# A change to a kernel

A Trainium2 kernel in raw Bass. Each change is traced through the code before it is run; then its result is given, and at the end why.

## The kernel

This version passes the check below. Parts that the changes do not touch are left out, as marked.

~~~python
from contextlib import ExitStack
import numpy as np
import concourse.bass as bass
from concourse import mybir
F32 = mybir.dt.float32
BF16 = mybir.dt.bfloat16
F32R = mybir.dt.float32r
ALU = mybir.AluOpType
ACT = mybir.ActivationFunctionType
AX = mybir.AxisListType
P = 128
B, T, D, H = 8, 512, 256, 16
HD = D // H
TT = T // P
KT = D // P
HT = P // HD
NT = B * TT
S = 1601
SC = -(-S // P)
EPS = 1e-5
def widths(total, step):
    return [min(step, total - i) for i in range(0, total, step)]
# ... lines 23 to 37 stand in the diff
            return ctx.enter_context(nc.sbuf_tensor(name, shape, dt))
        def sem(name):
            return ctx.enter_context(nc.semaphore(name))
        ps = ctx.enter_context(nc.psum_tensor("r_ps", [P, 8, 512], F32))
        ident = sb("r_ident", [P, P])
        decay = sb("r_decay", [P, H, P])
        qdecay = sb("r_qdecay", [P, KT, P])
        kscale = sb("r_kscale", [P, D])
        headmask = sb("r_headmask", [P, HPAIR])
        blockmask = sb("r_blockmask", [P, P])
        chunkdecay = sb("r_chunkdecay", [P, KT])
        meanw = sb("r_meanw", [P, P])
        wqkv = sb("r_wqkv", [P, KT, 3 * D])
        w_parts = [sb(f"r_w{part}", [P, KT, 3 * D], F32R) for part in ("_rounded", "_rest")]
        past = sb("r_past", [P, KT, HD])
        gw = sb("r_gw", [P, KT])
        gb = sb("r_gb", [P, KT])
# ... lines 55 to 69 stand in the diff
        rbst = sb("r_rbst", [P, TT, 6])
        rmv = sb("r_rmv", [P, 2])
        rs2 = sb("r_rs2", [P, 2])
        gs2 = sb("r_gs2", [P, 2])
        var = sb("r_var", [P, TT])
# ... lines 75 to 80 left out
        y = sb("r_y", [P, KT, T])
        x_loaded, consts = sem("x_loaded"), sem("r_consts")
        filled, drained_v, drained_a = sem("r_filled"), sem("r_drained_v"), sem("r_drained_a")
        rounded, chunk_stats = sem("r_rounded"), sem("r_chunk_stats")
        var_ready, std_ready = sem("var_ready"), sem("std_ready")
        xn_ready, past_ready = sem("xn_ready"), sem("past_ready")
        q_wide, q_decayed = sem("q_wide"), sem("q_decayed")
        stats_ready, stats_filled = sem("stats_ready"), sem("stats_filled")
        affine_ready, y_ready, y_filled = sem("affine_ready"), sem("y_ready"), sem("y_filled")
        x1_ready, vz_zero = sem("x1_ready"), sem("vz_zero")
        ident_loaded = sem("ident_loaded")
# ... lines 92 to 106 stand in the diff
            sp.dma_start(x_all[:, 0:TT, :], io["x"][0].rearrange("(n p) d -> p n d", p=P)).then_inc(x_loaded, 16)
            sp.dma_start(ident[:], io["ident"]).then_inc(ident_loaded, 16)
            sp.dma_start(wqkv[:], io["wqkv"].rearrange("(k p) n -> p k n", p=P)).then_inc(rw_loaded, 16)
            for t, name in ((kscale, "kscale"), (qdecay, "qdecay"), (headmask, "headmask"),
                            (blockmask, "blockmask"), (chunkdecay, "chunkdecay"), (meanw, "meanw"),
                            (decay, "decay"), (past, "past"), (gw, "gw"), (gb, "gb")):
                sp.dma_start(t[:], io[name]).then_inc(consts, 16)
            for b in range(1, B):
                sp.wait_ge(x_loaded, 16 * b)
                sp.dma_start(x_all[:, b * TT:(b + 1) * TT, :],
                             io["x"][b].rearrange("(n p) d -> p n d", p=P)).then_inc(x_loaded, 16)
            cross_inputs.load(sp, io)
        @block.tensor
# ... lines 120 to 128 stand in the diff
                        for f in range(KT):
                            m = pe.transpose(ps[:, Y_BANKS[half], t * D + f * P:t * D + (f + 1) * P],
                                             y[:, f, (2 * half + t) * P:(2 * half + t + 1) * P], ident[:])
                    m.then_inc(y_filled, 1)
# ... lines 133 to 142 stand in the diff
            def product(out_, lhs, rhs):
                for n, (l, r) in enumerate(SPLIT_PASSES):
                    for kk in range(KT):
# ... lines 146 to 303 stand in the diff
                nc.gpsimd.tensor_tensor(pool_carrier[:], ga[:], gbm[:], ALU.add)
                for f in range(KT):
# ... lines 306 to 328 stand in the diff
                    ins = nc.vector.bn_aggr(lmv[:, t, :], bst[:, t, :])
                link(ins)
                nc.vector.tensor_scalar(var[:], lmv[:, :, 1], EPS, None, ALU.add).then_inc(var_ready, 1)
# ... lines 332 to 360 stand in the diff
                nc.vector.scalar_tensor_tensor(out=rs2[:, 1:2], in0=rmv[:, 0:1], scalar=rmv[:, 0:1],
                                               in1=rmv[:, 1:2], op0=ALU.mult, op1=ALU.add).then_inc(stats_ready, 1)
            def batch_variance(b):
                dve.wait_ge(stats_filled, b + 1)
                link(nc.vector.tensor_copy(gs2[:], ps[:, R_BANKS, 0:2]))
# ... lines 366 to 451 stand in the diff
            for f in range(KT):
                ins = nc.vector.scalar_tensor_tensor(out=past_bd[:, f, :].rearrange("p (h e) -> p h e", h=HT),
                                                     in0=past_h[:, f], scalar=float(D), in1=mask_h[:, f],
# ... lines 455 to 474 stand in the diff
QPARTS = [0, 1, 0]
NB = len(KPARTS)
XR = NB * HD
MR = 2
ROWS = 64
PAIRS = GH // 2
FULL = S // 512
TAIL_AT = FULL * 512 - 1
TAIL = S - TAIL_AT
W_BANKS = 4
S_BANKS = 3
PIECE = 256
K_COLS = [(i * PIECE, w) for i, w in enumerate(widths(S, PIECE))]
Q_COLS = [(i * PIECE, w) for i, w in enumerate(widths(T, PIECE))]
NQ, NK = len(Q_COLS), len(K_COLS)
# ... lines 490 to 494 left out
BY_ACT = ("xnT", "q", "k", "v", "shift", "oT")
def maxima_items(g):
    out = []
    for pair in range(PAIRS):
        out += [("max", g, pair, half, t, i) for t in range(TT) for i in range(FULL) for half in range(2)]
        out += [("tails", g, pair, half) for half in range(2)]
# ... lines 501 to 507 left out
def pieces_of(prev, following):
    at = [[[] for _ in range(SC)] for _ in range(G)]
    def spread(g, chunks, items):
        for c, item in zip(chunks, items):
# ... lines 512 to 527 left out
def work_of(prev, following):
    first = [[[] for _ in range(SC)] for _ in range(G)]
    second = [[[] for _ in range(SC)] for _ in range(G)]
# ... lines 531 to 559 left out
def drains(items, by_act):
    return sum((item[0] in BY_ACT) == by_act for item in items)
PLANS = [work_of(b > 0, b < B - 1) for b in range(B)]
# ... lines 563 to 576 left out
def split_no(b, kind, f, i):
    if b == 0:
        ahead = {"q": NK + f * NQ, "k": f * (NK + KT * NQ)}
    else:
        ahead = {"q": f * NQ, "k": KT * NQ + f * NK}
    return b * SPLITS + ahead[kind] + i
class Stats:
    def __init__(self, nc, ctx):
        self.bst = ctx.enter_context(nc.sbuf_tensor("f_bst", [P, NT, 6], F32))
        self.mv = ctx.enter_context(nc.sbuf_tensor("f_mv", [P, NT, 2], F32))
        self.rows = (B - 1) * TT
class CrossInputs:
    def __init__(self, nc, ctx):
        def sb(name, shape):
            return ctx.enter_context(nc.sbuf_tensor(name, shape, F32))
        def sem(name):
            return ctx.enter_context(nc.semaphore(name))
        self.ident = sb("x_ident", [P, P])
# ... lines 595 to 599 left out
        self.probs = sb("x_probs", [P, 2 * GH, T])
# ... lines 601 to 611 left out
    def preset(self, pool):
        pool.memset(self.zero[:], 0.0).then_inc(self.zero_set, 1)
        pool.memset(self.ones(), 1.0).then_inc(self.ones_set, 1)
        for v in self.vst:
            pool.memset(v[:], 1.0).then_inc(self.vst_set, 1)
    def load_ctx(self, sp, io, b):
        sp.dma_start(self.ctxT[:], io["ctxT"][b].rearrange("(k p) c -> p k c", p=P)).then_inc(self.ctx_loaded, 16)
def cross_attention(nc, x_all, ln2, io, given, stats):
    with ExitStack() as ctx:
        def sb(name, shape, dt=F32):
            return ctx.enter_context(nc.sbuf_tensor(name, shape, dt))
        def sem(name):
            return ctx.enter_context(nc.semaphore(name))
        ps = ctx.enter_context(nc.psum_tensor("x_ps", [P, 8, 512], F32))
        PV, WORK = S_BANKS, S_BANKS + 1
        ident, ctxT = given.ident, given.ctxT
# ... lines 628 to 635 left out
        vst, probs, zero, ones = given.vst, given.probs, given.zero, given.ones()
# ... lines 637 to 641 left out
        xn, xnT = o_all, oT
# ... lines 643 to 650 left out
        filled, drained_v, drained_a = sem("w_filled"), sem("w_drained_v"), sem("w_drained_a")
# ... lines 652 to 662 left out
        def split(engine, ops, dst, n, count, w):
            engine.wait_ge(drained_a, count)
            whole = rest[:, n % WHOLE, 0:w]
            ops.tensor_tensor(dst(0), whole, zero[:].broadcast_to([P, w]), ALU.add).then_inc(split_step, 1)
            engine.wait_ge(split_step, n + 1)
            ops.tensor_tensor(dst(1), whole, dst(0), ALU.subtract).then_inc(split_done, 1)
            engine.wait_ge(split_done, n + 1)
        def split_q(engine, ops, b, f, i, count):
            if b:
                engine.wait_ge(q_spilled, b * 16)
            c, w = Q_COLS[i]
            split(engine, ops, lambda j: qp[:, f, j, c:c + w], split_no(b, "q", f, i), count, w)
        def split_k(engine, ops, b, f, i, count):
            c, w = K_COLS[i]
            if f:
                engine.wait_ge(k_spilled[0], b * 16 + 16)
            elif b:
                engine.wait_ge(k_spilled[1], b * 16)
# ... lines 681 to 683 left out
        def _(sp):
# ... lines 685 to 691 left out
            def load_group(b, g, which="qk"):
# ... lines 693 to 698 left out
                for name, dst, src, parts in (("q", qst[g], q_dram, QPARTS), ("k", kst[g], k_dram, KPARTS)):
                    for half in range(2 if name in which else 0):
                        for n, part in enumerate(parts):
                            at = half * ROWS + n * HD
                            rows = src[b, f, part, lo:lo + GH * HD, :].rearrange("(j h d) c -> h d j c", h=2, d=HD)
                            sp.dma_start(dst[at:at + HD, :, :].bitcast(F32), rows[half]).then_inc(kq_loaded[g], 16)
            def attended(b, g):
                sp.wait_ge(s_filled, GH * (b * CHUNKS + (g + 1) * SC))
            def load_shift(g, count):
                sp.wait_ge(drained_a, count)
# ... lines 709 to 726 left out
            for b in range(B):
                following = b < B - 1
                if following:
                    sp.wait_ge(drained_a, done(b - 1, ("v", SC - 1)))
                    if b == 0:
                        sp.wait_ge(drained_a, done(LEADER, ("k", KT - 1, NK - 1)))
# ... lines 733 to 749 left out
        def _(pe):
            pe.wait_ge(consts, 16 * NCONST)
            def tail(o, g, pair, half, t):
                rows = slice(half * ROWS, half * ROWS + XR)
                return pe.matmul(o[:, t * TAIL:(t + 1) * TAIL], qst[g][rows, pair, t * P:(t + 1) * P],
                                 kst[g][rows, pair, TAIL_AT:S], start=True, stop=True)
            def fill(b, n, g=0):
                item = STREAM[n]
                kind = item[0]
                if n >= W_BANKS:
                    pe.wait_ge(drained_a if STREAM[n - W_BANKS][0] in BY_ACT else drained_v, NTH[n - W_BANKS])
# ... lines 761 to 765 left out
                elif kind == "q":
                    _, f, i = item
                    pe.wait_ge(drained_a, done(b, ("xnT", 1)))
# ... lines 769 to 772 left out
                elif kind == "k":
                    _, f, i = item
# ... lines 775 to 786 left out
                elif kind == "max":
                    _, mg, pair, half, t, i = item
                    if (pair, half, t, i) == (0, 0, 0, 0):
                        pe.wait_ge(kq_loaded[mg], KQ * (1 if b < 0 else b + 1 + (mg <= g)))
                    rows = slice(half * ROWS, half * ROWS + XR)
                    m = pe.matmul(o, qst[mg][rows, pair, t * P:(t + 1) * P], kst[mg][rows, pair, i * 512:(i + 1) * 512],
                                  start=True, stop=True)
                elif kind == "tails":
                    _, mg, pair, half = item
                    if half == 0:
                        return
                    before = ps[:, WORK + (n - 1) % W_BANKS, :]
# ... lines 799 to 801 left out
                    m0.then_inc(filled, 1)
                elif kind == "shift":
                    pe.wait_ge(drained_v, done(b, ("tails", item[1], PAIRS - 1, 1)))
# ... lines 805 to 812 left out
                elif kind == "oT":
                    pe.wait_ge(drained_v, done(b, ("norm", G - 1)))
# ... lines 815 to 817 left out
                elif kind == "wo":
                    pe.wait_ge(drained_a, done(b, ("oT", 1)))
# ... lines 820 to 825 left out
            def values(b, g, q):
                if q == 0:
                    if b or g:
                        pe.wait_ge(pv_evac, b * G + g)
                    else:
                        pe.wait_ge(pv_zeroed, 1)
                    pe.wait_ge(v_ready, b * 2 * G + 2 * (g + 1))
                x = b * CHUNKS + g * SC + q
                pe.wait_ge(exp_done, GH * (x + 1))
                w = min(P, S - q * P)
                for j in range(GH):
                    slot = (GH * x + issued(j)) % (2 * GH)
                    m = pe.matmul(ps[32 * j:32 * j + HD + 1, PV, :], vst[g][0:w, q, j, :],
                                  probs[0:w, slot, :], start=q == 0, stop=q == SC - 1)
                m.then_inc(pv_used, 1)
            def issued(j):
                return 2 * (j // 2) + (1 - j % 2)
            def scores(b, g, c, pair):
                w = min(P, S - c * P)
                for h in (1, 0):
                    n = GH * (b * CHUNKS + g * SC + c) + issued(2 * pair + h)
                    if n >= S_BANKS:
                        pe.wait_ge(exp_done, n - S_BANKS + 1)
                    rows = slice(h * ROWS, h * ROWS + XR + MR)
                    pe.matmul(ps[0:w, n % S_BANKS, :], kst[g][rows, pair, c * P:c * P + w],
                              qst[g][rows, pair, :], start=True, stop=True).then_inc(s_filled, 1)
            def woven(b, g, c, pair, n, some):
                ahead = len(some) - 1 if some and all(item[0] == "max" for item in some) else 0
# ... lines 854 to 996 left out
            def link(ins):
                steps[0] += 1
                ins.then_inc(link_x, 1)
                dve.wait_ge(link_x, steps[0])
            def normalise(b):
                for t in range(TT):
                    row = b * TT + t
                    ins = nc.vector.tensor_scalar(xn[:, t, :], x_all[:, row, :], ln2[:, row, 0:1], ln2[:, row, 1:2],
                                                  ALU.subtract, ALU.mult)
                ins.then_inc(xn_ready, 1)
# ... lines 1007 to 1109 left out
        def sb(name, shape, dt=F32):
            return ctx.enter_context(nc.sbuf_tensor(name, shape, dt))
        def sem(name):
            return ctx.enter_context(nc.semaphore(name))
        ps = ctx.enter_context(nc.psum_tensor("f_ps", [P, 8, 512], F32))
        GATE, UP, SMALL, DOWN, MISC = 0, 2, 3, 4, 6
        RANK_AT, IDS_AT, SUMS_AT = 128, 288, 400
        ident = sb("f_ident", [P, P])
# ... lines 1118 to 1130 left out
        bst, mv = stats.bst, stats.mv
# ... lines 1132 to 1134 left out
        xn = sb("f_xn", [P, NT, D])
        xnT = sb("f_xnT", [P, KT, NT * P])
        logitsT = sb("f_logitsT", [P, T])
        logits = sb("f_logits", [P, NT, E])
        score = sb("f_score", [P, NT, E])
# ... lines 1140 to 1142 left out
        second = sb("f_second", [P, NT, E])
# ... lines 1144 to 1150 left out
        index = sb("f_index", [P, NT * TOPK], mybir.dt.uint32)
# ... lines 1152 to 1177 left out
        var_ready, std_ready, xn_ready = sem("f_var"), sem("f_std_ready"), sem("f_xn_ready")
# ... lines 1179 to 1403 left out
            def root(n):
                act.wait_ge(var_ready, n + 1)
                nc.scalar.activation(std[:, ROOTS[n]], mv[:, ROOTS[n], 1], ACT.Sqrt).then_inc(std_ready, 1)
# ... lines 1407 to 1497 left out
            def link(ins):
                steps[0] += 1
                ins.then_inc(link_f, 1)
                dve.wait_ge(link_f, steps[0])
# ... lines 1502 to 1516 left out
            def normalise(n):
                for t in range(n * TT, (n + 1) * TT):
                    ins = nc.vector.tensor_scalar(xn[:, t, :], x_all[:, t, :], mv[:, t, 0:1], rstd[:, t:t + 1],
                                                  ALU.subtract, ALU.mult)
                ins.then_inc(xn_ready, 1)
# ... lines 1522 to 1607 left out
            def keep_second(h):
                half = slice(h * HTILES, (h + 1) * HTILES)
                nc.vector.tensor_tensor(second[:, half, :], slot[:], slot_top[:].unsqueeze(2).broadcast_to([P, HTILES, E]),
                                        ALU.is_equal)
                link(nc.vector.tensor_tensor(
                    passed[:], etiles[1][0:1, E:].unsqueeze(1).broadcast_to([1, XTILES, E]),
                    tile_no[0:1, :].unsqueeze(2).broadcast_to([1, XTILES, E]), ALU.is_le))
                link(nc.vector.tensor_reduce(out=tile_e[:], in_=passed[:], axis=AX.X, op=ALU.add))
                nc.vector.tensor_scalar(expert_of[:, h, :], tile_e[:], E - 1.0, float(P), ALU.min,
                                        ALU.mult).then_inc(tiles_ready, 1)
# ... lines 1618 to 1726 left out
        x_all = ctx.enter_context(nc.sbuf_tensor("x_all", [P, NT, D], F32))
        ln2 = ctx.enter_context(nc.sbuf_tensor("ln2", [P, NT, 2], F32))
        stats = Stats(nc, ctx)
        rows = Rows(nc)
# ... lines 1731 to 1749 left out
    decay = np.where(diff[:, None, :] >= 0, gamma[None, :, None] ** np.maximum(diff, 0)[:, None, :].astype(f), 0)
    hs = head[:, None] + HT * np.arange(KT)[None, :]
    qdecay = gamma[hs][:, :, None] ** i[None, None, :].astype(f)
    kscale = np.repeat(gamma[None, :] ** (P - i)[:, None].astype(f), HD, axis=1)
# ... lines 1754 to 1810 left out
~~~

## The check

Each version is built for the chip and then run in the instruction-level simulator with its race detector on. The run must end, and the outputs must be finite and agree with the reference within bounds. A version can fail by a data race, a semaphore race, a deadlock, NaN or inf, wrong values, a read of memory that it has not written, or a refusal by the build. The simulator fills memory that was never written with NaN and refuses most reads of bytes that still belong to an earlier tile.

## Change 1, to the kernel above

~~~diff
--- before.py
+++ after.py
@@ -23,15 +23,26 @@
 R_BANKS = 6
 SPLIT_PASSES = ((1, 0), (0, 1), (0, 0))
 Y_BANKS = (7, 6)
-R_ITEMS = ("q", "q", "k", "k") + ("v",) * 4 + ("score",) * 8 + ("state", "state", "out") + 2 * (
-    ("score",) * 4 + ("state", "state", "out")) + ("xnT", "xnT", "out")
-R_LAST = R_ITEMS[:-3] + R_ITEMS[-1:]
+HPAIR = 2
 R_BY_ACT = ("q", "k", "out")
-R_LINKS = 17
-HPAIR = 2
-def r_drains(by_act, upto=None, items=R_ITEMS):
-    return sum((kind in R_BY_ACT) == by_act for kind in items[:upto])
-R_ACT, R_VEC = r_drains(True), r_drains(False)
+def r_items(b):
+    def score(c):
+        return [("score", b, c, i) for i in range(TT)]
+    def state(c):
+        return [("state", b, c, f) for f in range(KT)]
+    def ahead(kind):
+        return [(kind, b + 1, f) for f in range(KT)] if b < B - 1 else []
+    out = [[("out", b, c)] for c in range(TT)]
+    return ([("v", b, c) for c in range(TT)] + score(0) + score(1) + ahead("xnT") + state(0) + out[0] + score(2) + ahead("q")
+            + state(1) + out[1] + score(3) + ahead("k") + state(2) + out[2] + out[3])
+R_STREAM = [(kind, 0, f) for kind in ("xnT", "q", "k") for f in range(KT)] + [item for b in range(B) for item in r_items(b)]
+R_AT = {item: n for n, item in enumerate(R_STREAM)}
+R_NTH = [sum((item[0] in R_BY_ACT) == (last[0] in R_BY_ACT) for item in R_STREAM[:n + 1])
+         for n, last in enumerate(R_STREAM)]
+R_ROOTS = [("norm", 0)] + [root for b in range(B) for root in (
+    [("norm", b + 1)] * (b < B - 1) + [("batch", b - 1), ("second", b - 1)] * (b > 0))] + [("batch", B - 1), ("second", B - 1)]
+def root_no(kind, b):
+    return R_ROOTS.index((kind, b)) + 1
 def retention(nc, x_all, ln2, io, cross_inputs):
     with ExitStack() as ctx:
         def sb(name, shape, dt=F32):
@@ -55,15 +66,15 @@
         past_bd = sb("r_past_bd", [P, KT, P])
         xn = sb("r_xn", [P, TT, D])
         xnT = [sb(f"r_xnT{part}", [P, KT, T], F32R) for part in ("_rounded", "_rest")]
-        qT = sb("r_qT", [P, KT, T])
-        qwide = sb("r_qwide", [P, KT, HPAIR, T])
+        qT = [sb(f"r_qT{i}", [P, KT, T]) for i in range(2)]
+        qwide = [sb(f"r_qwide{i}", [P, KT, HPAIR, T]) for i in range(2)]
         qg = sb("r_qg", [P, KT, T])
-        kT = sb("r_kT", [P, KT, T])
+        kT = [sb(f"r_kT{i}", [P, KT, T]) for i in range(2)]
         kd = sb("r_kd", [P, TT, D])
         vz = sb("r_vz", [P, TT, H // 2, 4, HD])
         probs = sb("r_probs", [P, 2, H, P])
         state = sb("r_state", [P, TT, KT, P])
-        stmp = sb("r_stmp", [P, P])
+        stmp = sb("r_stmp", [P, KT, P])
         rT = sb("r_rT", [P, TT, KT, P])
         bst = sb("r_bst", [P, TT, 6])
         lmv = sb("r_lmv", [P, TT, 2])
@@ -92,15 +103,12 @@
         rw_loaded, rw_rounded, rw_split = sem("rw_loaded"), sem("rw_rounded"), sem("rw_split")
         link_r = sem("r_link")
         NCONST = 10
-        def wait_drained(engine, b, upto):
-            by_act = R_ITEMS[upto - 1] in R_BY_ACT
-            n = r_drains(by_act, upto if upto > 0 else len(R_ITEMS) + upto)
-            if upto <= 0:
-                n -= R_ACT if by_act else R_VEC
-            if by_act:
-                engine.wait_ge(drained_a, b * R_ACT + n)
-            else:
-                engine.wait_ge(drained_v, b * R_VEC + (KT + n))
+        def wait_drained(engine, item):
+            n = R_AT[item]
+            engine.wait_ge(drained_a if item[0] in R_BY_ACT else drained_v, R_NTH[n])
+        def read(engine, *item):
+            engine.wait_ge(filled, R_AT[item] + 1)
+            return ps[:, R_AT[item] % R_BANKS, :]
         block = ctx.enter_context(nc.Block())
         @block.sync
         def _(sp):
@@ -120,9 +128,14 @@
         def _(pe):
             def v_of(c, f):
                 return vz[:, c, f * HT // 2:(f + 1) * HT // 2, 0:4:3, :]
+            def bank(*item):
+                n = R_AT[item]
+                if n >= R_BANKS:
+                    wait_drained(pe, R_STREAM[n - R_BANKS])
+                return n % R_BANKS
             def turn_y(b):
                 pe.wait_ge(y_ready, (b + 1) * KT)
-                if not (isinstance(b, int) and b == 0):
+                if b:
                     pe.wait_ge(x1_ready, b * 2)
                 for half in range(2):
                     for t in range(2):
@@ -133,10 +146,10 @@
             def stats(b):
                 pe.wait_ge(stats_ready, b + 1)
                 pe.matmul(ps[:, R_BANKS, 0:2], meanw[:], rs2[:], start=True, stop=True).then_inc(stats_filled, 1)
-            def turn_rows(b, bank):
+            def turn_rows(b):
                 pe.wait_ge(xn_ready, b + 1)
                 for f in range(KT):
-                    o = bank()
+                    o = bank("xnT", b, f)
                     for t in range(TT):
                         m = pe.transpose(ps[:, o, t * P:(t + 1) * P], xn[:, t, f * P:(f + 1) * P], ident[:])
                     m.then_inc(filled, 1)
@@ -146,158 +159,162 @@
                         m = pe.matmul(out_, lhs(l, kk), rhs(r, kk), start=n == 0 and kk == 0,
                                       stop=n == len(SPLIT_PASSES) - 1 and kk == KT - 1)
                 return m
-            def batch(b, last=False):
-                k = [0]
-                first = isinstance(b, int) and b == 0
-                def bank():
-                    if not (first and k[0] < R_BANKS):
-                        wait_drained(pe, b, k[0] - R_BANKS + 1)
-                    k[0] += 1
-                    return (KT + k[0] - 1) % R_BANKS
-                pe.wait_ge(drained_v, b * R_VEC + KT)
-                for part in range(2):
-                    if part and not first:
+            def project(kind, b):
+                wait_drained(pe, ("xnT", b, KT - 1))
+                part = 0 if kind == "q" else 1
+                for f in range(KT):
+                    product(ps[:, bank(kind, b, f), :],
+                            lambda l, kk: w_parts[l][:, kk, part * D + f * P:part * D + (f + 1) * P],
+                            lambda r, kk: xnT[r][:, kk, :]).then_inc(filled, 1)
+            def values(b, c):
+                o = bank("v", b, c)
+                product(ps[:, o, D:2 * D], lambda l, kk: xnT[l][:, kk, c * P:(c + 1) * P],
+                        lambda r, kk: w_parts[r][:, kk, 2 * D:3 * D])
+                if c == 0:
+                    wait_drained(pe, ("k", b, KT - 1))
+                for f in range(KT):
+                    m = pe.transpose(ps[:, o, f * P:(f + 1) * P], kT[b % 2][:, f, c * P:(c + 1) * P], ident[:])
+                m.then_inc(filled, 1)
+            def scores(b, c):
+                banks = [bank("score", b, c, i) for i in range(TT)]
+                for f in range(KT):
+                    if c == 0:
+                        pe.wait_ge(q_wide, b * KT * HPAIR + (f + 1) * HPAIR)
+                    for i, o in enumerate(banks):
+                        rows = slice(32 * i, 32 * (i + 1))
+                        m = pe.matmul(ps[:, o, f * HPAIR * P:(f + 1) * HPAIR * P], kT[b % 2][rows, f, c * P:(c + 1) * P],
+                                      qwide[b % 2][rows, f, :, c * P:(c + 1) * P], start=True, stop=True)
+                        if f == KT - 1:
+                            m.then_inc(filled, 1)
+            def states(b, c):
+                if c == 0:
+                    wait_drained(pe, ("v", b, TT - 1))
+                for f in range(KT):
+                    pe.matmul(ps[:, bank("state", b, c, f), 0:P], kd[:, c, f * P:(f + 1) * P],
+                              v_of(c, f), start=True, stop=True).then_inc(filled, 1)
+            def output(b, c):
+                wait_drained(pe, ("state", b, c - 1, KT - 1) if c else ("score", b, 0, TT - 1))
+                if c == 1:
+                    pe.wait_ge(q_decayed, b + 1)
+                o = bank("out", b, c)
+                for f in range(KT):
+                    pe.matmul(ps[:, o, f * P:(f + 1) * P], past_bd[:, f, :], qT[b % 2][:, f, c * P:(c + 1) * P],
+                              start=f == 0, stop=False, skip_group_check=True)
+                    if c:
+                        pe.matmul(ps[:, o, f * P:(f + 1) * P], state[:, c, f, :], qg[:, f, c * P:(c + 1) * P],
+                                  start=False, stop=False, skip_group_check=True)
+                for f in range(KT):
+                    for odd in range(2):
+                        for pair in range(HT // 2):
+                            h = f * HT + 2 * pair + odd
+                            m = pe.matmul(ps[32 * pair:32 * (pair + 1), o, f * P:(f + 1) * P],
+                                          vz[:, c, h // 2, 2 * odd:2 * odd + 2, :].rearrange("p x d -> p (x d)"),
+                                          probs[:, c % 2, h, :], start=False,
+                                          stop=f == KT - 1 and odd == 1 and pair == HT // 2 - 1,
+                                          tile_position=(0, 32 * pair), skip_group_check=True)
+                m.then_inc(filled, 1)
+            def batch(b):
+                for c in range(TT):
+                    values(b, c)
+                    if c == 1 and b:
                         stats(b - 1)
-                    for f in range(KT):
-                        product(ps[:, bank(), :],
-                                lambda l, kk: w_parts[l][:, kk, part * D + f * P:part * D + (f + 1) * P],
-                                lambda r, kk: xnT[r][:, kk, :]).then_inc(filled, 1)
-                for c in range(TT):
-                    o = bank()
-                    product(ps[:, o, D:2 * D], lambda l, kk: xnT[l][:, kk, c * P:(c + 1) * P],
-                            lambda r, kk: w_parts[r][:, kk, 2 * D:3 * D])
-                    if c == 0:
-                        pe.wait_ge(drained_a, b * R_ACT + 2 * KT)
-                    for f in range(KT):
-                        m = pe.transpose(ps[:, o, f * P:(f + 1) * P], kT[:, f, c * P:(c + 1) * P], ident[:])
-                    m.then_inc(filled, 1)
-                def scores(c):
-                    banks = [bank() for _ in range(TT)]
-                    for f in range(KT):
-                        if c == 0:
-                            pe.wait_ge(q_wide, b * KT * HPAIR + (f + 1) * HPAIR)
-                        for i, o in enumerate(banks):
-                            rows = slice(32 * i, 32 * (i + 1))
-                            m = pe.matmul(ps[:, o, f * HPAIR * P:(f + 1) * HPAIR * P], kT[rows, f, c * P:(c + 1) * P],
-                                          qwide[rows, f, :, c * P:(c + 1) * P], start=True, stop=True)
-                            if f == KT - 1:
-                                m.then_inc(filled, 1)
-                def states(c):
-                    for f in range(KT):
-                        o = bank()
-                        pe.matmul(ps[:, o, 0:P], kd[:, c, f * P:(f + 1) * P],
-                                  v_of(c, f), start=True, stop=True).then_inc(filled, 1)
-                def output(c):
-                    pe.wait_ge(drained_v, b * R_VEC + (KT + r_drains(False, probs_item[c])))
-                    if c == 1:
-                        pe.wait_ge(q_decayed, b + 1)
-                    o = bank()
-                    for f in range(KT):
-                        pe.matmul(ps[:, o, f * P:(f + 1) * P], past_bd[:, f, :], qT[:, f, c * P:(c + 1) * P],
-                                  start=f == 0, stop=False, skip_group_check=True)
-                        if c:
-                            pe.matmul(ps[:, o, f * P:(f + 1) * P], state[:, c, f, :], qg[:, f, c * P:(c + 1) * P],
-                                      start=False, stop=False, skip_group_check=True)
-                    for f in range(KT):
-                        for odd in range(2):
-                            for pair in range(HT // 2):
-                                h = f * HT + 2 * pair + odd
-                                m = pe.matmul(ps[32 * pair:32 * (pair + 1), o, f * P:(f + 1) * P],
-                                              vz[:, c, h // 2, 2 * odd:2 * odd + 2, :].rearrange("p x d -> p (x d)"),
-                                              probs[:, c % 2, h, :], start=False,
-                                              stop=f == KT - 1 and odd == 1 and pair == HT // 2 - 1,
-                                              tile_position=(0, 32 * pair), skip_group_check=True)
-                    m.then_inc(filled, 1)
-                probs_item = [12, 18, 25, 32]
-                pe.wait_ge(drained_v, b * R_VEC + (KT + r_drains(False, 8)))
-                scores(0)
-                for c in range(1, TT):
-                    scores(c)
-                    if c == 1 and not (isinstance(b, int) and b == 0):
-                        turn_y(b - 1)
-                    states(c - 1)
-                    output(c - 1)
-                if not last:
-                    turn_rows(b + 1, bank)
-                output(TT - 1)
-                assert k[0] == len(R_LAST if last else R_ITEMS)
-            order_of_banks = iter(range(KT))
+                scores(b, 0)
+                scores(b, 1)
+                if b < B - 1:
+                    turn_rows(b + 1)
+                states(b, 0)
+                output(b, 0)
+                if b:
+                    turn_y(b - 1)
+                scores(b, 2)
+                if b < B - 1:
+                    project("q", b + 1)
+                states(b, 1)
+                output(b, 1)
+                scores(b, 3)
+                if b < B - 1:
+                    project("k", b + 1)
+                states(b, 2)
+                output(b, 2)
+                output(b, 3)
             pe.wait_ge(ident_loaded, 16)
-            turn_rows(0, lambda: next(order_of_banks))
+            turn_rows(0)
             pe.wait_ge(rw_split, 1)
             pe.wait_ge(consts, 16 * NCONST)
             pe.wait_ge(past_ready, 1)
-            batch(0)
-            with pe.Fori(1, B - 1) as b:
+            project("q", 0)
+            project("k", 0)
+            for b in range(B):
                 batch(b)
-            batch(B - 1, last=True)
             stats(B - 1)
             turn_y(B - 1)
         @block.scalar
         def _(act):
-            def root(n):
-                act.wait_ge(var_ready, n)
+            def root(kind, b):
+                act.wait_ge(var_ready, root_no(kind, b))
                 nc.scalar.activation(std[:], var[:], ACT.Sqrt).then_inc(std_ready, 1)
-            def read(b, k):
-                act.wait_ge(filled, b * len(R_ITEMS) + (KT + k + 1))
-                return ps[:, (KT + k) % R_BANKS, :]
-            def keep(b, k, dst):
-                nc.scalar.activation(dst, read(b, k), ACT.Copy).then_inc(drained_a, 1)
             def widen(b, f):
-                act.wait_ge(drained_a, b * R_ACT + (f + 1))
+                wait_drained(act, ("q", b, f))
                 for x in range(HPAIR):
-                    nc.scalar.activation(qwide[:, f, x, :], qT[:, f, :], ACT.Copy,
+                    nc.scalar.activation(qwide[b % 2][:, f, x, :], qT[b % 2][:, f, :], ACT.Copy,
                                          scale=headmask[:, x:x + 1]).then_inc(q_wide, 1)
-            def round_rows(b, k):
+            def round_rows(b):
                 for f in range(KT):
-                    nc.scalar.activation(xnT[0][:, f, :], read(b, k + f), ACT.Copy).then_inc(rounded, 1)
-            def keep_out(b, k, c):
-                nc.scalar.activation(rT[:, c].rearrange("p f t -> p (f t)"), read(b, k)[:, 0:D],
+                    nc.scalar.activation(xnT[0][:, f, :], read(act, "xnT", b, f), ACT.Copy).then_inc(rounded, 1)
+            def keep_q(b):
+                for f in range(KT):
+                    nc.scalar.activation(qT[b % 2][:, f, :], read(act, "q", b, f), ACT.Copy).then_inc(drained_a, 1)
+                    widen(b, f)
+            def keep_k(b):
+                for f in range(KT):
+                    nc.scalar.activation(kT[b % 2][:, f, :], read(act, "k", b, f), ACT.Copy).then_inc(drained_a, 1)
+            def keep_out(b, c):
+                nc.scalar.activation(rT[:, c].rearrange("p f t -> p (f t)"), read(act, "out", b, c)[:, 0:D],
                                      ACT.Copy).then_inc(drained_a, 1)
-            def batch(b, first=False, last=False):
-                outs = [k for k, kind in enumerate(R_LAST if last else R_ITEMS) if kind == "out"]
-                keep(b, 0, qT[:, 0, :])
-                widen(b, 0)
-                keep(b, 1, qT[:, 1, :])
-                keep(b, 2, kT[:, 0, :])
-                if not first:
-                    root(3 * b)
-                widen(b, 1)
-                keep(b, 3, kT[:, 1, :])
-                if not first:
-                    root(3 * b + 1)
+            def batch(b):
+                if b < B - 1:
+                    root("norm", b + 1)
+                if b:
+                    root("batch", b - 1)
+                if b < B - 1:
+                    round_rows(b + 1)
+                if b:
                     act.wait_ge(y_ready, b * KT)
-                keep_out(b, outs[0], 0)
-                if not last:
-                    root(2 if first else 3 * b + 2)
-                keep_out(b, outs[1], 1)
-                keep_out(b, outs[2], 2)
-                if not last:
-                    round_rows(b, R_ITEMS.index("xnT"))
-                keep_out(b, outs[3], 3)
-            root(1)
+                keep_out(b, 0)
+                if b < B - 1:
+                    keep_q(b + 1)
+                if b:
+                    root("second", b - 1)
+                keep_out(b, 1)
+                if b < B - 1:
+                    keep_k(b + 1)
+                keep_out(b, 2)
+                keep_out(b, 3)
+            root("norm", 0)
             act.wait_ge(rw_loaded, 16)
             nc.scalar.activation(w_parts[0][:], wqkv[:], ACT.Copy).then_inc(rw_rounded, 1)
-            round_rows(0, -KT)
+            round_rows(0)
             act.wait_ge(consts, 16 * NCONST)
-            batch(0, first=True)
-            with act.Fori(1, B - 1) as b:
+            keep_q(0)
+            keep_k(0)
+            for b in range(B):
                 batch(b)
-            batch(B - 1, last=True)
-            root(3 * B - 1)
-            root(3 * B)
+            root("batch", B - 1)
+            root("second", B - 1)
         @block.gpsimd
         def _(pool):
             nc.gpsimd.memset(vz[:], 0.0).then_inc(vz_zero, 1)
+            cross_inputs.preset(nc.gpsimd)
             pool.wait_ge(rw_rounded, 1)
             nc.gpsimd.tensor_tensor(w_parts[1][:], wqkv[:], w_parts[0][:], ALU.subtract).then_inc(rw_split, 1)
-            cross_inputs.preset(nc.gpsimd)
             pool.wait_ge(consts, 16 * NCONST)
             def decay_q(b):
-                pool.wait_ge(drained_a, b * R_ACT + KT)
+                wait_drained(pool, ("q", b, KT - 1))
+                if b:
+                    pool.wait_ge(filled, R_AT["out", b - 1, TT - 1] + 1)
                 qd = qdecay[:].unsqueeze(2).broadcast_to([P, KT, TT, P])
                 nc.gpsimd.tensor_tensor(qg[:].rearrange("p k (c t) -> p k c t", c=TT),
-                                        qT[:].rearrange("p k (c t) -> p k c t", c=TT), qd,
+                                        qT[b % 2][:].rearrange("p k (c t) -> p k c t", c=TT), qd,
                                         ALU.mult).then_inc(q_decayed, 1)
             def group_norm(b):
                 pool.wait_ge(affine_ready, b + 1)
@@ -306,23 +323,22 @@
                     nc.gpsimd.tensor_scalar(y[:, f, :].rearrange("p (c t) -> p c t", c=TT), rT[:, :, f, :], ga[:, f:f + 1], gbm[:, f:f + 1],
                                             ALU.mult, ALU.add).then_inc(y_ready, 1)
             decay_q(0)
-            with pool.Fori(1, B) as b:
+            for b in range(1, B):
                 decay_q(b)
                 group_norm(b - 1)
             group_norm(B - 1)
         @block.vector
         def _(dve):
             steps = [0]
-            base = [0]
             def link(ins):
                 steps[0] += 1
                 ins.then_inc(link_r, 1)
-                dve.wait_ge(link_r, base[0] + steps[0])
+                dve.wait_ge(link_r, steps[0])
             def carry_wait():
                 nc.vector.memset(carrier[:], 0.0)
             def row_moments(b):
                 for t in range(TT):
-                    ins = nc.vector.bn_stats(bst[:, t, :], x_all[:, bass.ds(b * TT + t, 1), :].rearrange("p o d -> p (o d)"))
+                    ins = nc.vector.bn_stats(bst[:, t, :], x_all[:, b * TT + t, :])
                 link(ins)
                 carry_wait()
                 for t in range(TT):
@@ -332,29 +348,29 @@
             def normalise_moments(b):
                 dve.wait_ge(x_loaded, b * 16 + 16)
                 row_moments(b)
-            def normalise(b, n):
-                dve.wait_ge(std_ready, n)
+            def normalise(b):
+                dve.wait_ge(std_ready, root_no("norm", b))
                 link(nc.vector.reciprocal(rstd[:], std[:]))
                 for t in range(TT):
-                    ins = nc.vector.tensor_scalar(xn[:, t, :], x_all[:, bass.ds(b * TT + t, 1), :].rearrange("p o d -> p (o d)"),
+                    ins = nc.vector.tensor_scalar(xn[:, t, :], x_all[:, b * TT + t, :],
                                                   lmv[:, t, 0:1], rstd[:, t:t + 1], ALU.subtract, ALU.mult)
                 ins.then_inc(xn_ready, 1)
             def second_moments(b):
                 for half in range(2):
                     dve.wait_ge(y_filled, b * 2 + (half + 1))
-                    xb = x_all[:, bass.ds(b * TT + 2 * half, 2), :]
+                    xb = x_all[:, b * TT + 2 * half:b * TT + 2 * half + 2, :]
                     nc.vector.tensor_tensor(xb, xb, ps[:, Y_BANKS[half], :].rearrange("p (t d) -> p t d", t=2),
                                             ALU.add).then_inc(x1_ready, 1)
                 dve.wait_ge(x1_ready, b * 2 + 2)
                 carry_wait()
                 row_moments(b)
-            def keep_second(b, n):
-                out = ln2[:, bass.ts(b, TT), :]
+            def keep_second(b):
+                out = ln2[:, b * TT:(b + 1) * TT, :]
                 nc.vector.tensor_copy(out[:, :, 0], lmv[:, :, 0])
-                dve.wait_ge(std_ready, n)
+                dve.wait_ge(std_ready, root_no("second", b))
                 link(nc.vector.reciprocal(out[:, :, 1], std[:]))
-            def batch_moments(chunks):
-                dve.wait_ge(chunk_stats, chunks)
+            def batch_moments(b):
+                dve.wait_ge(chunk_stats, (b + 1) * TT)
                 carry_wait()
                 link(nc.vector.bn_aggr(rmv[:], rbst[:]))
                 nc.vector.tensor_copy(rs2[:, 0:1], rmv[:, 0:1])
@@ -366,86 +382,78 @@
                 link(nc.vector.tensor_scalar(rmv[:, 0:1], gs2[:, 0:1], gs2[:, 0:1], None, ALU.mult))
                 link(nc.vector.tensor_scalar(rmv[:, 1:2], gs2[:, 1:2], rmv[:, 0:1], EPS, ALU.subtract, ALU.add))
                 nc.vector.tensor_copy(var[:], rmv[:, 1:2].broadcast_to([P, TT])).then_inc(var_ready, 1)
-            def batch_affine(n):
-                dve.wait_ge(std_ready, n)
+            def batch_affine(b):
+                dve.wait_ge(std_ready, root_no("batch", b))
                 link(nc.vector.reciprocal(rstd[:], std[:]))
                 link(nc.vector.tensor_scalar(ga[:], gw[:], rstd[:, 0:1], None, ALU.mult))
                 link(nc.vector.tensor_scalar(gbm[:], ga[:], gs2[:, 0:1], None, ALU.mult))
                 nc.vector.tensor_tensor(gbm[:], gb[:], gbm[:], ALU.subtract).then_inc(affine_ready, 1)
-            def keep_xnT(rows, f, o):
-                dve.wait_ge(rounded, rows * KT + (f + 1))
-                nc.vector.tensor_tensor(xnT[1][:, f, :], ps[:, o, :], xnT[0][:, f, :],
-                                        ALU.subtract).then_inc(drained_v, 1)
-            def batch(b, roots, first=False, last=False):
-                k = [0]
-                items = R_LAST if last else R_ITEMS
-                def item():
-                    while items[k[0]] in R_BY_ACT:
-                        k[0] += 1
-                    dve.wait_ge(filled, b * len(R_ITEMS) + (KT + k[0] + 1))
-                    k[0] += 1
-                    return (KT + k[0] - 1) % R_BANKS
-                if not first:
-                    batch_moments(b * TT)
+            def keep_xnT(b):
+                for f in range(KT):
+                    o = read(dve, "xnT", b, f)
+                    dve.wait_ge(rounded, b * KT + f + 1)
+                    nc.vector.tensor_tensor(xnT[1][:, f, :], o, xnT[0][:, f, :], ALU.subtract).then_inc(drained_v, 1)
+            def values(b, c):
+                o = read(dve, "v", b, c)
+                nc.vector.tensor_tensor(kd[:, c, :], o[:, 0:D], kscale[:], ALU.mult)
+                nc.vector.tensor_copy(vz[:, c, :, 0:4:3, :], o[:, D:2 * D].rearrange(
+                    "p (h x d) -> p h x d", x=2, d=HD)).then_inc(drained_v, 1)
+            def scores(b, c):
+                def heads(of, i):
+                    return of.rearrange("p (f i x) t -> p i f (x t)", f=KT, x=HPAIR)[:, i]
+                for i in range(TT):
+                    o = read(dve, "score", b, c, i)
+                    nc.vector.tensor_tensor(heads(probs[:, c % 2], i), o.rearrange("p (f t) -> p f t", f=KT),
+                                            heads(decay, i), ALU.mult).then_inc(drained_v, 1)
+            def states(b, c):
+                for f in range(KT):
+                    o = read(dve, "state", b, c, f)
+                    if c == 0:
+                        nc.vector.tensor_tensor(state[:, 1, f, :], o[:, 0:P], blockmask[:], ALU.mult).then_inc(drained_v, 1)
+                    else:
+                        wait_drained(dve, ("state", b, c - 1, f))
+                        link(nc.vector.tensor_tensor(stmp[:, f, :], o[:, 0:P], blockmask[:], ALU.mult))
+                        nc.vector.scalar_tensor_tensor(out=state[:, c + 1, f, :], in0=state[:, c, f, :],
+                                                       scalar=chunkdecay[:, f:f + 1], in1=stmp[:, f, :],
+                                                       op0=ALU.mult, op1=ALU.add).then_inc(drained_v, 1)
+            def output(b, c):
+                wait_drained(dve, ("out", b, c))
+                nc.vector.bn_stats(rbst[:, c, :], rT[:, c].rearrange("p f t -> p (f t)")).then_inc(chunk_stats, 1)
+            def batch(b):
+                if b:
+                    batch_moments(b - 1)
+                if b < B - 1:
+                    normalise_moments(b + 1)
+                values(b, 0)
+                values(b, 1)
+                if b < B - 1:
+                    normalise(b + 1)
+                if b:
                     batch_variance(b - 1)
-                for c in range(TT):
-                    o = item()
-                    nc.vector.tensor_tensor(kd[:, c, :], ps[:, o, 0:D], kscale[:], ALU.mult)
-                    nc.vector.tensor_copy(vz[:, c, :, 0:4:3, :], ps[:, o, D:2 * D].rearrange(
-                        "p (h x d) -> p h x d", x=2, d=HD)).then_inc(drained_v, 1)
-                    if c == 1 and not first:
-                        batch_affine(roots + 1)
-                def scores(c):
-                    def heads(of, i):
-                        return of.rearrange("p (f i x) t -> p i f (x t)", f=KT, x=HPAIR)[:, i]
-                    for i in range(TT):
-                        nc.vector.tensor_tensor(heads(probs[:, c % 2], i), ps[:, item(), :].rearrange("p (f t) -> p f t", f=KT),
-                                                heads(decay, i), ALU.mult).then_inc(drained_v, 1)
-                def states(c):
-                    for f in range(KT):
-                        o = item()
-                        if c == 0:
-                            nc.vector.tensor_tensor(state[:, 1, f, :], ps[:, o, 0:P], blockmask[:],
-                                                    ALU.mult).then_inc(drained_v, 1)
-                        else:
-                            link(nc.vector.tensor_tensor(stmp[:], ps[:, o, 0:P], blockmask[:], ALU.mult))
-                            nc.vector.scalar_tensor_tensor(out=state[:, c + 1, f, :], in0=state[:, c, f, :],
-                                                           scalar=chunkdecay[:, f:f + 1], in1=stmp[:],
-                                                           op0=ALU.mult, op1=ALU.add).then_inc(drained_v, 1)
-                            dve.wait_ge(drained_v, b * R_VEC + (KT + r_drains(False, k[0])))
-                def output(c):
-                    assert items[k[0]] == "out"
-                    k[0] += 1
-                    dve.wait_ge(drained_a, b * R_ACT + r_drains(True, k[0], items))
-                    nc.vector.bn_stats(rbst[:, c, :], rT[:, c].rearrange("p f t -> p (f t)")).then_inc(chunk_stats, 1)
-                scores(0)
-                scores(1)
-                if not first:
+                values(b, 2)
+                values(b, 3)
+                if b:
+                    batch_affine(b - 1)
+                scores(b, 0)
+                scores(b, 1)
+                if b < B - 1:
+                    keep_xnT(b + 1)
+                states(b, 0)
+                output(b, 0)
+                scores(b, 2)
+                if b:
                     second_moments(b - 1)
-                states(0)
-                output(0)
-                if not first:
-                    keep_second(b - 1, roots + 2)
-                scores(2)
-                if not last:
-                    normalise_moments(b + 1)
-                states(1)
-                output(1)
-                if not last:
-                    normalise(b + 1, roots + (1 if first else 3))
-                scores(3)
-                states(2)
-                output(2)
-                if not last:
-                    for f in range(KT):
-                        keep_xnT(b + 1, f, item())
-                output(3)
-                assert k[0] == len(R_LAST if last else R_ITEMS)
+                states(b, 1)
+                output(b, 1)
+                if b:
+                    keep_second(b - 1)
+                scores(b, 3)
+                states(b, 2)
+                output(b, 2)
+                output(b, 3)
             normalise_moments(0)
-            normalise(0, 1)
-            for f in range(KT):
-                dve.wait_ge(filled, f + 1)
-                keep_xnT(0, f, f)
+            normalise(0)
+            keep_xnT(0)
             dve.wait_ge(consts, 16 * NCONST)
             past_h = past[:].unsqueeze(2).broadcast_to([P, KT, HT, HD])
             mask_h = blockmask[:].rearrange("p (h e) -> p h e", h=HT).unsqueeze(1).broadcast_to([P, KT, HT, HD])
@@ -455,20 +463,13 @@
                                                      op0=ALU.mult, op1=ALU.mult)
             ins.then_inc(past_ready, 1)
             dve.wait_ge(vz_zero, 1)
-            batch(0, 1, first=True)
-            base[0], steps[0] = steps[0], 0
-            before = base[0]
-            with dve.Fori(1, B - 1) as b:
-                base[0] = (b - 1) * R_LINKS + before
-                batch(b, 3 * b - 1)
-            assert steps[0] == R_LINKS, steps[0]
-            base[0], steps[0] = before + (B - 2) * R_LINKS, 0
-            batch(B - 1, 3 * B - 4, last=True)
-            batch_moments(B * TT)
+            for b in range(B):
+                batch(b)
+            batch_moments(B - 1)
             batch_variance(B - 1)
-            batch_affine(3 * B - 1)
+            batch_affine(B - 1)
             second_moments(B - 1)
-            keep_second(B - 1, 3 * B)
+            keep_second(B - 1)
 G = 4
 GH = H // G
 KPARTS = [1, 0, 0]
~~~

### Trace

1. Hunks in order.
- Constants: `R_STREAM`, `R_AT`, `R_NTH`, `R_ROOTS` and `root_no` replace `R_ITEMS`.
- `qT`, `qwide` and `kT` are doubled; `stmp` becomes `[P, KT, P]`.
- `wait_drained` and `read` are keyed by item (`drained_a`, `drained_v`, `filled`, banks 0 to 5).
- PE: `bank`, `turn_y`, `turn_rows`.
- PE: unrolled; q and k are projected one batch ahead; `stats` and `turn_y` move. ACT: roots and copies reordered. Pool: `preset` earlier, new `filled` wait.
- Pool and DVE: Python loops, `link_r` without `base`, static slices.
- DVE helpers take `b` and use `root_no`.
- DVE: `batch` reordered; the self-wait in `states` moves.
- DVE main loop unrolled.

2. Stream numbering. The prefix has 6 items. A batch has 36, starting at 6+36b. Relative positions: v 0-3, score0 4-7, score1 8-11, xnT 12-13, state0 14-15, out0 16, score2 17-20, q 21-22, state1 23-24, out1 25, score3 26-29, k 30-31, state2 32-33, out2 34, out3 35. Batch 7 has 30, so `filled` ends at 288. PE's `batch` increments `filled` in this order. ACT drains out0, q, q, out1, k, k, out2, out3. DVE drains v, score0, score1, xnT, state0, score2, state1, score3, state2. Both orders agree with `R_NTH`.

3. Bank reuse. `bank` waits for the drain of item n-6, the previous user of bank n%6. An xnT bank has two readers: could ACT and DVE collide? `dve.wait_ge(rounded, b * KT + f + 1)` puts DVE after ACT, and DVE's `drained_v` releases the bank. On bank 6, `stats(b - 1)` waits for `stats_ready`, raised after `second_moments(b - 2)` waited on `x1_ready`. `turn_y(b - 1)` waits for `y_ready`, which follows `affine_ready` and so the linked `gs2` copy.

4. Can the waits form a cycle in a middle batch?
- PE v0 and v1 need drains 30 and 31 of the previous batch; `stats(b - 1)` needs `batch_moments`, DVE's first call.
- `normalise(b + 1)` needs ACT's first root, which needs only `normalise_moments`. `batch_variance` needs `stats`, issued before v2.
- Score1 needs drains 2-5; xnT 6-7; state0 8-9; out0 10.
- `turn_y` and `keep_out(b, 0)` need `group_norm(b - 1)`. It sits behind `decay_q(b)`, whose waits are met in batch b-1, and needs `batch_affine`, which precedes DVE's `scores`.
- Score2 needs 11-14; q needs 15-16. `root("second")` needs `second_moments`, which needs score2 and `turn_y` only.
- Score3 needs 20-23; k needs 24-25, and ACT drains 25 after that root; state2 needs 26-27.
In batch 7, score2 (15-18) needs 9-12 and score3 (22-25) needs 16-19, each drained before DVE blocks on anything later. No cycle appears.

5. Roots. `var_ready` order on DVE: norm 0, norm 1, then norm 2, batch 0, second 0, and so on; batch 7 gives batch 6, second 6, then batch 7, second 7. ACT and `R_ROOTS` list the same. Is `var` overwritten before ACT reads it? Each write follows the previous root's `std_ready` wait: `normalise` precedes `batch_variance`, `batch_affine` precedes `second_moments`, `keep_second` precedes the next `normalise_moments`. `std` is rewritten only after a `var_ready` that follows `link(nc.vector.reciprocal(...))`.

6. Same-engine neighbours on DVE. The Trainium skill, "VectorE: DVE Perf Modes", warns that consecutive DVE operations need a semaphore for a read after a write. `lmv` of batch b+1 is consumed by `normalise` before `second_moments` rewrites it. `rstd` is read by `normalise` and rewritten in `batch_affine`, with three links of `batch_variance` between. The removed self-wait in `states` is replaced by `wait_drained(dve, ("state", b, c - 1, f))`, which covers the read of `state[:, c, f, :]` and the reuse of `stmp[:, f, :]`.

7. `xn` and `xnT` are single buffers. `normalise(b + 1)` writes `xn` after `keep_xnT(b)` waited on `filled` for the transposes that read it. `round_rows(b + 1)` overwrites `xnT[0]` after item 12 is filled. The Trainium skill, "TensorE: Matmul & The Clock Gate", states that matmuls start and end in program order, so `values(b, 3)` has finished by then. `project` reads after `wait_drained(pe, ("xnT", b, KT - 1))`; `values(b + 1, c)` comes later and before the next overwrite.

8. Double buffers. `qT[0]`, `qwide[0]` and `kT[0]` are written by `keep_q(0)` and `keep_k(0)`; index 1 is written in batch 0 and first read in batch 1, apart from `widen(1, f)` and `decay_q(1)`, which wait for their drains. `keep_q(b + 1)` overwrites the slot of b-1 after item 21 is filled, behind all PE reads of b-1; Pool's read was covered by `pe.wait_ge(q_decayed, ...)` in `output(b - 1, 1)`. `q_wide` for b=1, f=1 is 4+4=8, the count after `keep_q(1)`.

9. `qg` is single. q of batch b is drained at item 22 of batch b-1, while outputs 1 to 3 still read `qg`. `pool.wait_ge(filled, R_AT["out", b - 1, TT - 1] + 1)` holds Pool back; for b=1 that is 42. The same wait puts the write of `y` after `turn_y(b - 2)`.

10. `probs`, `state`, `kd`, `vz`, `rT`. `output(b, c)` waits for drains 15, 24 and 33 at c=1, 2, 3, later on DVE than score drains 11, 20 and 29; c=0 waits for 7. Score2 rewrites `probs[:, 0]` after item 17 is filled, behind out0; score3 is likewise behind out1. The removed wait for the v drains returns in `states` at c=0, ahead of the first reads of `kd` and `vz`. `act.wait_ge(y_ready, b * KT)` guards `rT`. `ga` is rewritten after `second_moments(b - 2)` saw `y_filled`.

11. `preset` is three kinds of memset on cross-attention buffers with their own semaphores, now after the `vz` memset; they share no name with `w_parts`. `x_loaded` has one DMA in flight at a time through `sp.wait_ge(x_loaded, 16 * b)`.

12. Space. Growth per partition is 4096+8192+4096+512 = 16896 bytes. Printed retention tiles sum to about 119.5 KiB; `x_all`, `ln2` and `Stats` add 33.25; `x_ident` and `x_probs` add 16.5, giving about 169 KiB. The Trainium skill, "SBUF — State Buffer", gives about 208 KiB usable. The shapes of `ctxT`, `vst` and the other cross inputs are left out, so the total cannot be formed.

13. Weighing. No printed line yields a race, cycle or unwritten read; operands keep their engines and memories. The riskiest new access is Pool's early write of `qg`, closed by the `filled` wait on `R_AT["out", b - 1, TT - 1] + 1`. SBUF space remains the open point, with about 39 KiB unclaimed by printed tiles. The version should pass.

Verdict before the run: it passes the check (chance of passing: 72 in 100).

### Result

The version passed the check. It also gave the right result on a Trainium2 chip.

## Why change 1 passed

A near version failed with a data race:

~~~text
RaceCondition: Single-core race (core 0)
WRITE(r_stmp) without proper synchronization with prior op READ(r_stmp) which is DVE instruction #61, but this WRITE is only synchronized with DVE instructions through #60.
[cut]
~~~

From that version to this one:

~~~diff
--- before.py
+++ after.py
@@ -75,5 +75,5 @@
         probs = sb("r_probs", [P, 2, H, P])
         state = sb("r_state", [P, TT, KT, P])
-        stmp = sb("r_stmp", [P, P])
+        stmp = sb("r_stmp", [P, KT, P])
         rT = sb("r_rT", [P, TT, KT, P])
         bst = sb("r_bst", [P, TT, 6])
@@ -412,8 +412,8 @@
                         nc.vector.tensor_tensor(state[:, 1, f, :], o[:, 0:P], blockmask[:], ALU.mult).then_inc(drained_v, 1)
                     else:
-                        link(nc.vector.tensor_tensor(stmp[:], o[:, 0:P], blockmask[:], ALU.mult))
                         wait_drained(dve, ("state", b, c - 1, f))
+                        link(nc.vector.tensor_tensor(stmp[:, f, :], o[:, 0:P], blockmask[:], ALU.mult))
                         nc.vector.scalar_tensor_tensor(out=state[:, c + 1, f, :], in0=state[:, c, f, :],
-                                                       scalar=chunkdecay[:, f:f + 1], in1=stmp[:],
+                                                       scalar=chunkdecay[:, f:f + 1], in1=stmp[:, f, :],
                                                        op0=ALU.mult, op1=ALU.add).then_inc(drained_v, 1)
             def output(b, c):
~~~

The tightest place is `states` on DVE, where the change removed the self-wait on `drained_v` that followed each `scalar_tensor_tensor`. In the earlier kernel that wait protected the single `stmp`.

The deciding rule comes from the message: a DVE write needs a semaphore wait or an explicit drain covering an earlier DVE read of the same bytes. The page cited in step 6 measures only a read after a write, so harm from this write after a read on a chip is not run.

In the near version, at c=1, f=0 reads `in1=stmp[:]`, and f=1 then writes `stmp[:]`. The latest DVE instruction that a wait has covered is f=0's own write, through its `link`; the `wait_drained` after it names the older c=0 drain. That fits "synchronized with DVE instructions through #60", and the count agrees: 19 DVE instructions precede `batch(0)` and 40 more precede `states(0, 1)`, so #60 is f=0's write and #61 its `scalar_tensor_tensor`.

This version gives each f its own `stmp[:, f, :]` and puts `wait_drained(dve, ("state", b, c - 1, f))` before the write. At c=2 that wait names the very instruction that read the slice at c=1. At c=1 it names the c=0 drain, which is later on DVE than the previous batch's read. By reading (not run), the split is the edit that removes the race: with one `stmp`, f=1 waits on the wrong reader even when the wait is moved. With the split and the wait left after the write, each reader is still covered by the `link` on the other f's next write, which is later on DVE.

The trace in hindsight. Step 6 decided it: `wait_drained(dve, ("state", b, c - 1, f))` covers the reuse of `stmp[:, f, :]`, where the near version raced. It cited the rule for a read after a write, while that race was a write after a read. Step 13 ranked `qg` riskiest instead.

Step 12 is slightly low: "about 119.5 KiB" recounts to 122792 bytes, 119.9 KiB, so the total is 169.7 and step 13's "about 39 KiB unclaimed" is about 38. Step 12 rested on left-out shapes; the pass settles that SBUF space suffices.

To carry over. When a self-wait is removed or moved in a raw Bass loop that reuses a scratch buffer on DVE, find for each write the last instruction that read those bytes, and check that a wait placed before the write covers it.
